# A change to a kernel

A Trainium2 kernel in raw Bass. Each change is traced through the code before it is run; then its result is given, and at the end why.

## The inputs

From the reference program:

~~~python
kernel_name = 'mk_adaln_ffn_d4_seqx_r4_2f38bd'
~~~

The reference program's inputs, by name, type and shape:

~~~text
x: float32 [32, 64, 1024]
cond_128: float32 [32, 128]
fside_S_0: float32 [64]
L0_cond_W0: float32 [128, 128]
L0_cond_b0: float32 [128]
L0_cond_W1: float32 [128, 128]
L0_cond_b1: float32 [128]
L0_cond_W2: float32 [128, 8]
L0_cond_b2: float32 [8]
L0_cond_weight: float32 [8, 64, 64, 1]
L0_cond_bias_k: float32 [8, 64]
L0_ffn_route_w: float32 [8, 1024]
L0_ffn_A: float32 [8, 16, 1024]
L0_ffn_Bw: float32 [8, 1024, 16]
L1_cond_weight: float32 [64, 16, 9]
L1_cond_c_weight: float32 [64, 128]
L1_ffn_weight: float32 [1024, 1024]
L1_ffn_bias: float32 [1024]
L2_cond_weight: float32 [64, 16, 9]
L2_cond_c_weight: float32 [64, 128]
L2_ffn_base_w: float32 [1024, 1024]
L2_ffn_base_b: float32 [1024]
L2_ffn_A: float32 [64, 1024]
L2_ffn_B: float32 [16, 1024, 64]
L2_ffn_router_w: float32 [16, 1024]
L3_cond_W0: float32 [128, 128]
L3_cond_b0: float32 [128]
L3_cond_W1: float32 [128, 128]
L3_cond_b1: float32 [128]
L3_cond_W2: float32 [128, 8]
L3_cond_b2: float32 [8]
L3_cond_weight: float32 [8, 64, 64, 1]
L3_cond_bias_k: float32 [8, 64]
L3_ffn_gate_w: float32 [1024, 8]
L3_ffn_up_w: float32 [1024, 2048]
L3_ffn_down_w: float32 [2048, 1024]
L3_ffn_fc1_w: float32 [1024, 512]
L3_ffn_fc2_w: float32 [512, 1024]
L3_ffn_expert_w: float32 [512, 512]
L3_ffn_ln_gamma: float32 [1024]
L3_ffn_ln_beta: float32 [1024]
~~~

## The kernel

This version passes the check below. Parts that the changes do not touch are left out, as marked.

~~~python
from contextlib import ExitStack
import concourse.bass as bass
from concourse import mybir
F32 = mybir.dt.float32
F32R = mybir.dt.float32r
ALU = mybir.AluOpType
ACT = mybir.ActivationFunctionType
AX = mybir.AxisListType
P = 128
BATCH, CH, D = 32, 64, 1024
NT = BATCH * CH // P
KC = D // P
HALF = D // 2
QC = HALF // P
COND = 128
NK = 8
TAPS, PAD, GROUPS = 9, 4, 4
GI = CH // GROUPS
E0, R0 = 8, 16
# ... lines 20 to 27 left out
PACK = [("cT", BATCH), ("w0_0", P), ("w0_1", P), ("w1_0", P), ("w1_1", P), ("w2_0", NK), ("w2_1", NK), ("b0_0", 1), ("b0_1", 1),
        ("b1_0", 1), ("b1_1", 1), ("cw", 2 * CH)]
KR = BATCH + NK
# ... lines 31 to 50 left out
class Scope:
# ... lines 52 to 57 left out
    def banks(self, name, n):
        return [self.ctx.enter_context(self.nc.psum_tensor(f"{name}{i}", [P, HALF], F32)) for i in range(n)]
# ... lines 60 to 62 left out
    def sems(self, names):
        return [self.semaphore(n) for n in names.split()]
# ... lines 65 to 69 left out
    def clear(self):
        numbers = sorted(sem.num for sem in self.owned)
# ... lines 72 to 121 left out
LEAD = 8
SLOTS = LEAD + 1
LAG0 = 5
XS = 4
TURN_AT = {s: LEAD + s - 4 for s in range(4, 4 + NT - LEAD)}
# ... lines 127 to 130 left out
def turning(t):
    return t % 2 if t < LEAD else 0
def first_buffers(nc):
    def at(name, address, shape, dt=F32):
        return place(nc, UPPER, name, address, shape, dt)
    names = {"pack": at("cond_pack", 198592, [P, sum(n for _, n in PACK)]), "rows": at("cond_rows", 201376, [BATCH, 2 * NK + 2 * CH])}
    names["agg"] = at("mix_sums", 128960, [2 * BATCH, CH * CH])
    free = 162336
    for name, shape in (("bk", [KR, P + CH]), ("h0", [P, 2 * BATCH]), ("h1", [P, 2 * BATCH]), ("lg", [BATCH, 2, NK]), ("ex", [BATCH, 2, NK]),
                        ("att", [BATCH, 2, KR]), ("m", [BATCH, 2]), ("z", [BATCH, 2]), ("rz", [BATCH, 2]), ("attT", [KR, 2 * BATCH]),
                        ("ctx12", [BATCH, 2 * CH]), ("bias3", [BATCH, CH]), ("scb", [P, KC]), ("den", [P, KC]), ("quo", [P, KC]),
# ... lines 142 to 150 left out
    names["hp"] = at("h_in", 224096, [P, SLOTS, P + E0])
    names["h"], names["wh"], names["whT"] = at("h_mixed", 190656, [P, P + E0]), at("wh", 191200, [P, P]), at("whT", 191712, [P, P])
    names["small"] = at("l0_small", 192224, [P, 24])
    return names
def phase_first(nc, K, A, SC):
    with ExitStack() as ctx:
        s_ = Scope(nc, ctx)
        buf = first_buffers(nc)
        pack, rows, agg, bk, h0, h1, lg, ex, att, m2, z, rz, attT, ctx12, bias3, scb, den, quo, scb127, tmp, xT, hp, h, wh, whT, small = [
            buf[n] for n in ("pack rows agg bk h0 h1 lg ex att m z rz attT ctx12 bias3 scb den quo scb127 tmp xT hp h wh whT small").split()]
        kern, wa, wb, X, Xs = K["kern"], K["l0_wa"], K["l0_wb"], K["X"] + [buf["X"]], K["Xs"] + [buf["Xs"]]
        x = K["y1T"][:].rearrange("p t k j -> p t (k j)")
        raw = x[:, LEAD:LEAD + KC, :]
        cut, at_ = {}, 0
        for name, n in PACK:
            cut[name] = pack[:, at_:at_ + n]
            at_ += n
# ... lines 168 to 173 stand in the diff
        (pm,) = s_.banks("pmix", 1)
        po = s_.banks("po", 2)
        pv = s_.banks("pv", 2)
        in_mm, mid_mm = (pm, pv[0]), (po[0], po[1])
        (pack_loaded, rows_loaded, kern_loaded, att_zeroed, ident_zeroed, ident_made, ones_made, desc_made, zeroed, edges, ctx_mm, ctx_out,
         mlp, gelus, mlp_step, exps, att_turned, bias_mm, bias0_out, bias3_out, agg_mm, agg_out, suma_mm, suma_out,
         w_step, rounded, turned, taken, scb_turned, scb_out) = s_.sems(
            "pack_loaded rows_loaded kern_loaded att_zeroed ident_zeroed ident_made ones_made desc_made mats_zeroed edges_zeroed ctx_mm "
            "ctx_out mlp_mm gelus mlp_step exps att_turned bias_mm bias0_out bias3_out agg_mm agg_out suma_mm suma_out "
            "w_step w_rounded w_turned w_taken scb_turned scb_out")
# ... lines 184 to 192 stand in the diff
        fc1T = A["fc1T"].rearrange("(l p) h -> p l h", p=P)
        block = s_.block()
        @block.sync
        def _(sp):
# ... lines 197 to 214 stand in the diff
                    sp.wait_ge(x1_made, 2 * (s + 1))
                    sp.dma_start(SC["x1"][s], x[:, s, :]).then_inc(x1_stored[s % 4], 16)
                    for c in SPLIT_AT.get(s, ()):
                        sp.wait_ge(turned, 2 * (c + 1))
                        x_in(LEAD + c)
                t = s if s < AHEAD else s - 1
                if s != AHEAD:
                    sp.wait_ge(x1_stored[t % 4], 16 * (t // 4 + 1))
                    if t >= XS:
                        sp.wait_ge(conv_done, 2 * (t - XS + 1))
                    elif t == XS - 1:
                        sp.wait_ge(h_mm, LEAD)
# ... lines 227 to 229 left out
        def _(pool):
            pool.memset(att[:], 0.0).then_inc(att_zeroed, 1)
            pool.memset(K["ident"][:], 0.0).then_inc(ident_zeroed, 1)
            pool.memset(K["ones"][:], 1.0).then_inc(ones_made, 1)
# ... lines 234 to 239 left out
            pool.wait_ge(ctx_out, 1)
            for i in range(2):
                pool.dma_start(SC["ctx"][i], ctx12[:, i * CH:(i + 1) * CH]).then_inc(stored_ctx, 16)
            pool.wait_ge(bias3_out, 1)
            pool.dma_start(SC["bias3"], bias3[:]).then_inc(stored_bias, 16)
            pool.wait_ge(agg_out, 8)
            for i in range(2):
                pool.dma_start(SC["mats"][i], agg[i * BATCH:(i + 1) * BATCH, :]).then_inc(stored_agg, 16)
            pool.wait_ge(zeroed, 1)
            pool.wait_ge(stored_agg, 32)
            src = SC["mats"][0].rearrange("(t b) (i o) -> b i t o", b=2, i=CH)
            for b in range(2):
                half = slice(b * CH, (b + 1) * CH)
                pool.dma_start(K["mats0"][half, :, half], src[b]).then_inc(mats_loaded, 16)
# ... lines 254 to 256 left out
            pool.wait_ge(h_mm, LEAD + 1)
            pool.dma_start(K["fcA"][:], fc1T[:, :, 0:4 * P]).then_inc(K["fc_loaded"], 16)
            pool.wait_ge(h_mm, LEAD + 3)
            pool.dma_start(K["exp"][:], A["L3_ffn_expert_w"].rearrange("(l p) m -> p l m", p=P)).then_inc(K["fc_loaded"], 16)
            pool.wait_ge(h_mm, NT)
# ... lines 262 to 267 left out
        def _(pe):
            def turn_x(t):
                pe.wait_ge(x_loaded[t % LEAD], 16 * (t // LEAD + 1))
                if t == 0:
                    pe.wait_ge(ident_made, 1)
                if t == LEAD:
                    pe.wait_ge(taken, 2 * KC)
                for i in range(2):
                    if t >= 1:
                        pe.wait_ge(xT_made, 2 * (t - 1) + i + 1)
                    for j in range(4):
                        k = 4 * i + j
                        last = pe.transpose(pt[i][:, j * P:(j + 1) * P], x[:, t, k * P:(k + 1) * P], K["ident"][:])
# ... lines 281 to 289 stand in the diff
                last.then_inc(h_mm, 1)
            def weight(c):
                pe.wait_ge(rounded, c + 1)
                for i in range(2):
                    if c:
                        pe.wait_ge(taken, 2 * (c - 1) + i + 1)
                    else:
                        pe.wait_ge(xT_made, 2 * LEAD)
                    for j in range(4):
                        k = 4 * i + j
                        last = pe.transpose(pt[i][:, j * P:(j + 1) * P], raw[:, c, k * P:(k + 1) * P], K["ident"][:])
                    last.then_inc(turned, 1)
            def turn_scales():
                for c in range(KC):
                    pe.transpose(pv[c // 4][:, (c % 4) * P:(c % 4 + 1) * P], scb127[:, c:c + 1].to_broadcast([P, P]),
                                 K["ident"][:]).then_inc(scb_turned, 1)
            def conv(t, b):
                if b == 0:
                    if t == 0:
                        pe.wait_ge(K["taps_loaded"], 16 * 4)
                        pe.wait_ge(scb_out, 2)
                    pe.wait_ge(X_loaded[t % XS], 16 * KC * (t // XS + 1))
                    pe.wait_ge(Xs_made, 2 * (t + 1))
                if t >= 1:
                    pe.wait_ge(y_made, 2 * (t - 1) + b + 1)
                conv_windows(pe, pv[b][:], K["taps"][0], X[t % XS], Xs[t % XS], b).then_inc(conv_done, 1)
            def early_latent(n):
                if n == 0:
                    pe.wait_ge(K["fc_loaded"], 16 * 4)
                    pe.wait_ge(xT_made, 2 * NT)
                for l in range(NLAT):
                    last = pe.matmul(pt[n][:], K["fcA"][:, l, n * P:(n + 1) * P], K["exp"][:, l, :], start=l == 0, stop=l == NLAT - 1)
                last.then_inc(early_mm, 1)
            pe.wait_ge(pack_loaded, 16)
# ... lines 324 to 365 stand in the diff
                if s < NT:
                    pe.wait_ge(hp_made, s + 1)
                    if s >= 1:
                        pe.wait_ge(route, RS * (s - 1) + 1)
                        pe.wait_ge(whT_made, s)
# ... lines 371 to 376 stand in the diff
                if s in HEAD_AT:
                    head(HEAD_AT[s])
                if s == LAG0 - 2:
                    turn_scales()
                if s in TURN_AT:
                    turn_x(TURN_AT[s])
                for c in SPLIT_AT.get(s, ()):
                    weight(c)
                if 0 <= s - 1 < NT:
# ... lines 386 to 391 stand in the diff
                        pe.matmul(po[i][:], whT[:], wb[:, i * HALF:(i + 1) * HALF], start=True, stop=True).then_inc(o_mm, 1)
                if s < NT:
                    pe.wait_ge(wh_made, s + 1)
                    if s >= 1:
                        pe.wait_ge(whT_made, s)
                    pe.transpose(pm[:, 2 * P:3 * P], wh[:], K["ident"][:]).then_inc(wh_turned, 1)
                if NT <= s < NT + EARLY:
                    early_latent(s - NT)
        @block.scalar
        def _(act):
            def turned_x(t):
                for i in range(2):
                    act.wait_ge(xT_mm, 2 * t + i + 1)
                    if t >= 2 and i == 0:
                        act.wait_ge(h_mm, t if t > LEAD else t - 1)
                    act.copy(xT[turning(t)][:, 4 * i:4 * i + 4, :], pt[i][:].rearrange("k (p o) -> k p o", p=4)).then_inc(xT_made, 1)
            def head_out(t):
                act.wait_ge(h_mm, t + 1)
# ... lines 410 to 444 stand in the diff
                t = s - LAG0 + 1
                if 0 <= t < NT:
                    act.wait_ge(X_loaded[t % XS], 16 * KC * (t // XS + 1))
                    if t >= XS:
                        act.wait_ge(conv_done, 2 * (t - XS + 1))
                    if t == 0:
                        act.wait_ge(edges, 2 * XS)
                    shift_windows(act, Xs[t % XS], X[t % XS], Xs_made)
                if s in TURN_AT:
                    turned_x(TURN_AT[s])
                for c in SPLIT_AT.get(s, ()):
                    for i in range(2):
                        act.wait_ge(turned, 2 * c + i + 1)
                        act.copy(K["cbT"][:, 4 * i:4 * i + 4, c * P:(c + 1) * P],
                                 pt[i][:].rearrange("p (k o) -> p k o", k=4)).then_inc(taken, 1)
                if s < NT:
                    act.wait_ge(wh_turned, s + 1)
                    if s >= 1:
                        act.wait_ge(o_mm, 2 * s)
                    act.copy(whT[:], pm[:, 2 * P:3 * P]).then_inc(whT_made, 1)
                t = {NT - 1: NT - 2, NT + 1: NT - 1}.get(s)
                if t:
                    act.wait_ge(x1_stored[t % 4], 16 * (t // 4 + 1))
                    act.wait_ge(conv_done, 2 * (t - XS + 1))
                    load_windows(act, SC["x1"], t, X[t % XS], X_loaded[t % XS], range(1, KC, 2))
                n = s - NT - 1
                if 0 <= n < EARLY:
                    act.wait_ge(early_mm, n + 1)
                    act.wait_ge(m_mm, NT)
                    act.copy(K["g_out"][:, n, :], pt[n][:]).then_inc(early_out, 1)
# ... lines 475 to 478 left out
        def _(dve):
# ... lines 480 to 490 left out
            def weight_round(c):
                dve.tensor_scalar(raw[:, c, :], raw[:, c, :], quo[:, c:c + 1], ROUND, ALU.mult, ALU.add).then_inc(w_step, 1)
                dve.wait_ge(w_step, W0 + QUOTS + c + 2)
                dve.tensor_scalar(raw[:, c, :], raw[:, c, :], ROUND, None, ALU.subtract).then_inc(rounded, 1)
            def conv_out(t, b):
                dve.wait_ge(conv_done, 2 * t + b + 1)
# ... lines 497 to 499 left out
                dve.tensor_tensor(K["y1T"][:, t, :, b * CH:(b + 1) * CH], pv[b][:].rearrange("k (p c) -> k p c", p=KC),
# ... lines 501 to 508 left out
            dve.tensor_tensor(ctx12[:], pv[1][0:BATCH, 0:2 * CH], fside, ALU.add).then_inc(ctx_out, 1)
            dve.wait_ge(mlp, 6)
            dve.tensor_tensor(lg[:].rearrange("b i k -> b (i k)"), pm[0:BATCH, 0:2 * NK], b2, ALU.add).then_inc(mlp_step, 1)
            dve.wait_ge(mlp_step, 1)
            dve.tensor_reduce(m2[:].unsqueeze(2), lg[:], AX.X, ALU.max).then_inc(mlp_step, 1)
            dve.wait_ge(mlp_step, 2)
            dve.tensor_tensor(lg[:], lg[:], m2[:].unsqueeze(2).to_broadcast([BATCH, 2, NK]), ALU.subtract).then_inc(mlp_step, 1)
            dve.wait_ge(exps, 1)
            dve.tensor_reduce(z[:].unsqueeze(2), ex[:], AX.X, ALU.add).then_inc(mlp_step, 1)
            dve.wait_ge(mlp_step, 4)
            dve.reciprocal(rz[:], z[:]).then_inc(mlp_step, 1)
            dve.wait_ge(mlp_step, 5)
            dve.wait_ge(att_zeroed, 1)
# ... lines 522 to 527 stand in the diff
                dve.tensor_copy(K["bias0"][half, :], pm[half, 0:BATCH].rearrange("o (t b) -> o b t", b=2)[:, b]).then_inc(bias0_out, 1)
            dve.tensor_copy(bias3[:], pm[0:BATCH, 2 * CH:3 * CH]).then_inc(bias3_out, 1)
            edge(Xs[XS - 1])
# ... lines 531 to 540 stand in the diff
                t = s - LAG0
                if t >= 0:
                    conv_out(t, 0)
                if s < NT:
                    at = RS * s
                    dve.wait_ge(m_mm, s + 1)
                    dve.scalar_tensor_tensor(out=h[:], in0=K["sumA"][:], scalar=K["bias0"][:, s:s + 1], in1=pm[:, 0:P + E0],
                                             op0=ALU.mult, op1=ALU.add).then_inc(route, 1)
                    dve.wait_ge(route, at + 1)
                    logits = h[:, P:P + E0]
                    dve.tensor_reduce(m, logits, AX.X, ALU.max).then_inc(route, 1)
                    dve.wait_ge(route, at + 2)
                    dve.scalar_tensor_tensor(out=key, in0=logits, scalar=m, in1=K["desc"][:, E2 - E0:E2], op0=ALU.is_ge,
                                             op1=ALU.mult).then_inc(route, 1)
                    dve.wait_ge(route, at + 3)
                    dve.tensor_reduce(kmax, key, AX.X, ALU.max).then_inc(route, 1)
                    dve.wait_ge(route, at + 4)
                    dve.tensor_scalar(gain, key, kmax, m, ALU.is_equal, ALU.mult).then_inc(route, 1)
                    dve.wait_ge(route, at + 5)
                    if s >= 1:
# ... lines 561 to 566 stand in the diff
                    conv_out(t, 1)
                    dve.wait_ge(y_made, 2 * (t + 1))
                    dve.tensor_reduce(K["top"][:, t, :].unsqueeze(2), K["y1T"][:, t, :, :], AX.X, ALU.max,
                                      apply_absolute_value=True).then_inc(topped, 1)
                if s == LAG0 - 1:
                    dve.wait_ge(scb_turned, KC)
                    for i in range(2):
                        dve.tensor_copy(K["scb_row"][:, i * HALF:(i + 1) * HALF], pv[i][:]).then_inc(scb_out, 1)
                if 0 <= s - 1 < NT:
                    slot = x[:, s - 1, :]
                    for i in range(2):
                        dve.wait_ge(o_mm, 2 * (s - 1) + i + 1)
                        half = slice(i * HALF, (i + 1) * HALF)
                        dve.tensor_tensor(slot[:, half], po[i][:], slot[:, half], ALU.add).then_inc(x1_made, 1)
            dve.wait_ge(topped, NT)
            dve.wait_ge(scb_out, 2)
def conv_windows(pe, out, taps, x, xs, b):
    rows = out.rearrange("k (p c) -> k p c", p=KC)
    for g in range(GROUPS):
        cols = rows[:, :, g * GI:(g + 1) * GI]
        pe.matmul(cols, x[:, b * GROUPS + g, :], taps[0][:, g, :], start=True, stop=False)
        last = pe.matmul(cols, xs[:, b * GROUPS + g, :], taps[1][:, g, :], start=False, stop=True)
    return last
def load_windows(sp, dram, t, dst, sem, parts=range(KC)):
    view = dram.rearrange("t (n c) (p k) -> t p c n k", n=2 * GROUPS, p=KC)
    for p in parts:
        sp.dma_start(dst[p * GI:(p + 1) * GI, :, :], view[t, p]).then_inc(sem, 16)
def shift_windows(act, xs, x, sem):
    act.copy(xs[0:CH, :, 0:P - 1], x[0:CH, :, 1:P]).then_inc(sem, 1)
    act.copy(xs[CH:P, :, 1:P], x[CH:P, :, 0:P - 1]).then_inc(sem, 1)
# ... lines 597 to 611 left out
def l0_buffers(s_):
# ... lines 613 to 617 left out
    names["l0_wb"] = s_.sb("l0_wb", [P, D])
    names["taps0"] = [s_.sb(f"taps0{i}", [P, GROUPS, P]) for i in range(2)]
    names["bias0"], names["sumA"] = s_.sb("bias0", [P, NT]), s_.sb("sumA", [P, P + E0])
    s_.sb("l0_locals", [P, SMALL - NT - P - E0 + 4 * D + D])
    names["l0_wa"] = s_.sb("l0_wa", [P, KC, P + E0])
# ... lines 623 to 632 left out
def l1_buffers(s_):
# ... lines 634 to 646 left out
    names["pf"], names["pv"] = s_.banks("pf", 2), s_.banks("pw", 2)
    return names
def phase_l1(nc, K, A, SC, s_, buf, ahead):
    y, X, Xs = K["y1T"], K["X"], K["Xs"]
    base_hi, base_lo = K["l2_base"]
    x1, x2, bias, y2, stage, mag, peak, row, tmp, pf, pv, pt, pb, pg = [buf[n] for n in (
        "x1 x2 bias y2 stage mag peak row tmp pf pv pt pb pg").split()]
# ... lines 654 to 658 left out
    (bias_loaded, base_loaded, kept, mag_made, peaked, turned, quoted, spread, scaled, rounded, z_hi, z_lo, f_mm, xb, x2_part, x2_made,
     Xs_made, conv_done, y2_made, base_rounded, base_rest, g_mm, g_out) = s_.sems(
# ... lines 661 to 672 left out
    def shift_tile(act, t):
        act.wait_ge(X_loaded[t % 3], 16 * KC * (t // 3 + 1))
        if t >= 3:
            act.wait_ge(conv_done, 2 * (t - 2))
        shift_windows(act, Xs[t % 3], X[t % 3], Xs_made)
    def conv_half(pe, t, b):
        if b == 0:
            pe.wait_ge(X_loaded[t % 3], 16 * KC * (t // 3 + 1))
            pe.wait_ge(Xs_made, 2 * (t + 1))
        if t >= 1:
            pe.wait_ge(y2_made, 2 * (t - 1) + b + 1)
        conv_windows(pe, pv[b][:], K["taps"][1], X[t % 3], Xs[t % 3], b).then_inc(conv_done, 1)
# ... lines 685 to 687 left out
    def conv_out_half(dve, t, b):
        dve.wait_ge(conv_done, 2 * t + b + 1)
# ... lines 690 to 693 left out
        dve.tensor_tensor(y2[:, t % 2, :, b * CH:(b + 1) * CH], pv[b][:].rearrange("k (p c) -> k p c", p=KC),
# ... lines 695 to 698 left out
    def sync(sp):
        sp.dma_start(bias[:], A["L1_ffn_bias"].partition_broadcast(P)).then_inc(bias_loaded, 16)
# ... lines 701 to 706 left out
        def windows_in(t):
            sp.wait_ge(x2_stored[t % 2], 16 * (t // 2 + 1))
            if t >= 3:
                sp.wait_ge(conv_done, 2 * (t - 2))
            load_windows(sp, SC["x2"], t, X[t % 3], X_loaded[t % 3])
        for s in range(NT):
# ... lines 713 to 715 left out
            if 0 <= t < KC:
                if t:
                    sp.wait_ge(base_rest, t)
                sp.dma_start(stage[:], A["l2_base"][:, t, :]).then_inc(base_loaded, 16)
# ... lines 720 to 729 left out
    def gpsimd(pool):
        ahead["tables"](pool)
# ... lines 732 to 745 left out
    def scalar(act):
        def high(t):
# ... lines 748 to 750 left out
            act.copy(z[t][0][:], y[:, t, :, :]).then_inc(z_hi, 1)
# ... lines 752 to 759 left out
        def latent_out(n):
            act.wait_ge(g_mm, n + 1 - EARLY)
            act.wait_ge(g_stored[n % 2], 16 * (n // 2))
            act.copy(gout[:, n % 2, :], pg[n % 2][:]).then_inc(g_out, 1)
# ... lines 764 to 780 left out
        for s in range(2, NT):
# ... lines 782 to 801 left out
            if 0 <= k < KC:
                act.wait_ge(base_loaded, 16 * (k + 1))
                act.wait_ge(z_lo, k + 1)
                act.copy(base_hi[:, k, :], stage[:]).then_inc(base_rounded, 1)
# ... lines 806 to 814 left out
    def vector(dve):
# ... lines 816 to 859 left out
        def scaled_out(t, h):
            half = slice(h * HALF, (h + 1) * HALF)
# ... lines 862 to 869 left out
        def residual(t, h):
            half = slice(h * HALF, (h + 1) * HALF)
# ... lines 872 to 948 left out
    def tensor(pe):
# ... lines 950 to 965 left out
        def product(t, h):
            if t >= 1:
                pe.wait_ge(x2_part, 2 * (t - 1) + h + 1)
            for k in range(KC):
                last = split_product(pe, pf[h][:], [v[:, k, :] for v in z[t]],
                                     [K["cbT"][:, k, h * HALF:(h + 1) * HALF]], k == 0, k == KC - 1)
# ... lines 972 to 1029 left out
    return dict(sync=sync, gpsimd=gpsimd, scalar=scalar, vector=vector, tensor=tensor, conv=conv, conv_out=conv_out,
                shift_tile=shift_tile, store_y2=store_y2, turned=turned, peaked=peaked, scaled=scaled, conv_done=conv_done,
                y2_made=y2_made, y2_stored=y2_stored, x2_stored=x2_stored, x2_made=x2_made, x2_part=x2_part, base_rest=base_rest, f_mm=f_mm, y2=y2)
def l2_buffers(nc, s_):
# ... lines 1034 to 1072 left out
    names["rT"] = [both(f"pair_rT{i}", (LAST, TABLES)[i], [P, HALF], 4 * HALF) for i in range(2)]
# ... lines 1074 to 1080 left out
    names["ea"], names["tr"], names["po"] = s_.banks("l2_ea", 2), s_.banks("l2_tr", 2), s_.banks("l2_po", 4)
# ... lines 1082 to 1095 left out
def l3_buffers(nc, s_):
# ... lines 1097 to 1103 left out
    names["x3b"], names["act_f"] = at("l3_x3b", slot(0), [P, 2, D]), at("hidden", slot(5), [P, 2, HALF])
# ... lines 1105 to 1114 left out
    names["pu"] = s_.ctx.enter_context(nc.psum_tensor("pu", [P, 4 * HALF], F32))
    names["pd"] = [s_.banks(f"pd{v}_", 2) for v in range(2)]
    return names
def phase_l2(nc, K, A, SC, s_, buf, first, prior):
    B, B_raw, y2s, y2, war, blank, lg, below, every, pos, expert_of, ids, G, Gd, res, brow, brow_raw, bias_tmp, val, taken, pick = [buf[n] for n in (
        "B B_raw y2s y2 war blank lg below every pos expert_of ids G Gd res brow brow_raw bias_tmp val taken pick").split()]
    half_tmp, rT, eo, x3, d, mats, bias3, y3, y3h, y, y_raw, ea, tr, po = [buf[n] for n in (
        "half_tmp rT eo x3 d mats bias3 y3 y3h y y_raw ea tr po").split()]
# ... lines 1123 to 1129 left out
    po = [po[0:2], po[2:4]]
    out_banks = [ea, po[1]]
    py = [ea, tr]
# ... lines 1133 to 1137 left out
    (war_loaded, tables_step, blank_stored, r_mm, routed_out, y2_hi, y2_lo, base_mm, x3p_made, bias_zeroed, bias_loaded, bias_hi, bias_lo,
     ones_cut, gate_hi, gate_lo, ids_made, route, exps, rank_mm, val_stored, B_top, B_half, B_rest) = s_.sems(
        "l2_war_loaded route_tables blank_stored router_mm router_out y2_hi y2_lo base_mm x3_base l2_bias_zeroed l2_bias_loaded l2_bias_hi "
        "l2_bias_lo ones_cut gate_hi gate_lo pair_ids route_step exp_done rank_mm pairs_stored l2_B_top l2_B_half l2_B_rest")
    (row_ids, twice, tr_mm, r_hi, r_lo, eo_mm, eo_act, eo_dve, mats_zeroed, d_first, x3_made, y_mm, y3_made, y3_hi, y3_lo) = s_.sems(
        "row_ids pair_twice pair_turned rT_hi rT_lo expert_mm expert_out_act expert_out_dve mats3_zeroed delta_first x3_made y3_mm y3_made "
        "y3_hi y3_lo")
    def chunk(c):
        return slice(c * HALF, (c + 1) * HALF)
    def rows_of(g):
        return min(4, NEXP - 4 * g)
    def load_war(act):
        act.dma_start(war[:], A["l2_war"]).then_inc(war_loaded, 16)
# ... lines 1151 to 1153 left out
    def first_y2_high(act):
        for c in range(2):
            act.wait_ge(y_loaded[c], 16)
            act.copy(y2s[0][:, chunk(c)], y2[:, chunk(c)]).then_inc(y2_hi, 1)
# ... lines 1158 to 1180 left out
    def router_out(act, t):
# ... lines 1182 to 1186 left out
        act.copy(lg[:, t, :], ea[t % 2][:, R2:R2 + E2]).then_inc(routed_out, 1)
        act.copy(res[:, t, :], ea[t % 2][:, 0:R2]).then_inc(routed_out, 1)
    def all_expert_rows(eng):
        for b, sem in enumerate(eo_stored):
            eng.wait_ge(sem, 16 * len(range(b, NEXP, 4)))
# ... lines 1192 to 1195 left out
    def sync(sp):
# ... lines 1197 to 1209 left out
        def B_in(q):
            sp.dma_start(B_raw[:, 2 * q:2 * q + 2, :], A["l2_B"][:, 2 * q:2 * q + 2, :]).then_inc(B_loaded[q // 2], 16)
# ... lines 1212 to 1224 left out
        sp.wait_ge(prior["conv_done"], 2 * (NT - 2))
        for row in (brow_raw[0:1, :], brow_raw[BR - 1:BR, :], bias_tmp[BR - 1:BR, :]):
            sp.dma_start(row, A["L2_ffn_base_b"].partition_broadcast(1)).then_inc(bias_loaded, 16)
# ... lines 1228 to 1243 left out
        sp.wait_ge(prior["conv_done"], 2 * (NT - 1))
# ... lines 1245 to 1299 left out
    def gpsimd(pool):
        pool.wait_ge(prior["base_rest"], KC)
        pool.memset(brow_raw[:], 0.0).then_inc(bias_zeroed, 1)
        pool.wait_ge(prior["conv_done"], 2 * NT)
# ... lines 1304 to 1336 left out
    def scalar(act):
        def y2_high(t, c):
            act.wait_ge(y_loaded[c], 16 * (t + 1))
            act.wait_ge(base_mm, 2 * (t - 1) + c + 1)
            act.copy(y2s[0][:, chunk(c)], y2[:, chunk(c)]).then_inc(y2_hi, 1)
        def B_split(e):
# ... lines 1343 to 1348 left out
            act.copy(half_tmp[R2:P, :], B_raw[R2:P, e, :]).then_inc(B_half, 1)
            act.copy(B[0:R2, e, :], B_raw[0:R2, e, :]).then_inc(B_top, 1)
        def pair_rows_twice(g):
# ... lines 1352 to 1355 left out
            act.copy(Gd[:, g % 2, 0:n, :, :], G[:, g % 3, 0:n, 0:R2].unsqueeze(2).to_broadcast([P, n, 2, R2])).then_inc(twice, 1)
        def r_high(g):
# ... lines 1358 to 1361 left out
            act.copy(rT[g % 2][0][:, 0:n], tr[g % 2][:, 0:n]).then_inc(r_hi, 1)
        def expert_out(i):
# ... lines 1364 to 1366 left out
            act.copy(eo[i % 4][:, 0:HALF], out_banks[i % 2][0][:]).then_inc(eo_act, 1)
# ... lines 1368 to 1375 left out
        act.wait_ge(K["l2_loaded"], 16)
        act.copy(K["gate_s"][:, :, 0, :], K["gate"][:]).then_inc(gate_hi, 1)
        act.copy(K["ones_r"][:], K["ones"][:]).then_inc(ones_cut, 1)
# ... lines 1379 to 1382 left out
        act.copy(brow[:], brow_raw[:]).then_inc(bias_hi, 1)
# ... lines 1384 to 1389 left out
        act.activation(ex[:], ex[:], ACT.Exp).then_inc(exps, 1)
        act.wait_ge(route, 11)
        act.activation(e2[:], e2[:], ACT.Exp).then_inc(exps, 1)
# ... lines 1393 to 1416 left out
        for s in range(9):
# ... lines 1418 to 1420 left out
            for t in mixed_tiles(s):
                act.wait_ge(y3_made, 2 * (t + 1))
                if t < NT // 2:
# ... lines 1424 to 1427 left out
                    act.copy(y[0][:, :, cols], y_raw[:, :, cols]).then_inc(y3_hi, 1)
                else:
                    if NT // 2 + 2 <= t < NT - 2:
                        act.wait_ge(y3_stored[t % 2], 32 * ((t - NT // 2) // 2))
                    act.copy(y3h[y3_slot(t)][:], y3[y3_slot(t)][:]).then_inc(y3_hi, 1)
# ... lines 1433 to 1440 left out
    def vector(dve):
# ... lines 1442 to 1444 left out
        def base_out(t):
# ... lines 1446 to 1449 left out
            for h in range(2):
                dve.tensor_tensor(x3[t][:, chunk(h)], po[t % 2][h][:], x3[t][:, chunk(h)], ALU.add).then_inc(x3p_made, 1)
# ... lines 1452 to 1454 left out
        def spread(small):
            return small.unsqueeze(2).to_broadcast([P, NT, E2])
# ... lines 1457 to 1549 left out
        def expert_out(i):
# ... lines 1551 to 1553 left out
            dve.tensor_copy(eo[i % 4][:, HALF:D], out_banks[i % 2][1][:]).then_inc(eo_dve, 1)
# ... lines 1555 to 1642 left out
    def tensor(pe):
        def base_part(t, k, h):
            return split_product(pe, po[t % 2][h][:], [v[:, k * P:(k + 1) * P] for v in y2s],
# ... lines 1646 to 1659 left out
        def base_bias(t):
# ... lines 1661 to 1663 left out
            for h in range(2):
                last = pe.matmul(po[t % 2][h][:], K["ones_r"][0:BR, :], brow[:, chunk(h)], start=False, stop=True)
# ... lines 1666 to 1692 left out
        def expert_tile(i):
# ... lines 1694 to 1700 left out
            for h in range(2):
                for part in range(2):
                    last = pe.matmul(out_banks[i % 2][h][:], rT[g % 2][part][:, n * P:(n + 1) * P],
                                     B[:].rearrange("p e o -> p (e o)")[:, bass.ds(at + h * HALF, HALF)], start=part == 0, stop=part == 1)
# ... lines 1705 to 1756 left out
    return dict(sync=sync, gpsimd=gpsimd, scalar=scalar, vector=vector, tensor=tensor, y_ready=y_ready, y3_stored=y3_stored,
                x3b_stored=x3b_stored, x3p_made=x3p_made, y3_made=y3_made,
                ahead=dict(war=load_war, y2_load=load_first_y2, y2_high=first_y2_high, y2_low=first_y2_low, tables=make_tables,
# ... lines 1760 to 1765 left out
def phase_l3(nc, K, A, SC, out, s_, buf, prior):
    HT = NT // 2
    TOK = HT * P
    NB = TOK // HALF
# ... lines 1770 to 1776 left out
    pu = [pu_all[:, q * HALF:(q + 1) * HALF] for q in range(2 * NB)]
# ... lines 1778 to 1780 left out
    up_hi, up_lo, dn_hi, dn_lo, up_mm, relu, squared, h_hi, h_lo, dn_mm, added = s_.sems(
        "up_hi up_lo down_hi down_lo up_mm relu squared hid_hi hid_lo down_mm added")
    g_mm, gT_made, g_turned, g_out, topped, g_summed = s_.sems(
        "gate_mm gateT_made gate_turned gate_out gate_topped gate_summed")
    gamma_loaded, eps_set, centred, ssq_made, rooted, inverted, weighed, out_made = s_.sems(
# ... lines 1786 to 1788 left out
    def first_raw(sp, i):
        sp.dma_start(raw[i][:], tile_of(A["up"], i)).then_inc(up_loaded[i], 16)
    def mixed_stored(eng):
        for sem in x3b_stored:
            eng.wait_ge(sem, 16 * NT // 4)
        for sem in y3_stored:
            eng.wait_ge(sem, 32 * NT // 4)
    def first_up_hi(act, i):
        act.wait_ge(up_loaded[i], 16)
        act.copy(up[i][0][:], raw[i][:]).then_inc(up_hi, 1)
# ... lines 1799 to 1820 left out
    def sync(sp):
        for stored in K["g_stored"]:
            sp.wait_ge(stored, 16 * KC // 2)
        def pair(g, j, u, lat, asked=False):
            ups, downs, c = (SC["g2"], A["fc2"], 2 * j - NINT) if lat else (A["up"], A["down"], 2 * j)
# ... lines 1826 to 1831 left out
        for half in range(2):
            for r in range(2):
                pair(NPAIR * half + r, r, r, False, asked=half == 0 and r == 0)
            if half == 0:
                sp.wait_ge(y3_stored[1], 32 * NT // 4)
                sp.dma_start(gamma[:], A["L3_ffn_ln_gamma"].partition_broadcast(P)).then_inc(gamma_loaded, 16)
# ... lines 1838 to 1842 left out
    def gpsimd(pool):
        def load_y(g):
            for sem in y3_stored:
                pool.wait_ge(sem, 32 * NT // 4)
            for n in range(NB):
                pool.wait_ge(up_mm, Q * (g + 1) - NB + 1 + n)
                for part in range(2):
                    cols = slice(n * HALF, (n + 1) * HALF)
                    pool.dma_start(y[part][:, :, cols], SC["y3"][part][:, :, cols]).then_inc(y_loaded[n], 16)
        def add_beta(half):
            for sem in x3b_stored:
                pool.wait_ge(sem, 16 * NT // 4)
            for T in range(HT * half, HT * (half + 1)):
                pool.dma_start(tile_of(SC["x3b"], T), A["L3_ffn_ln_beta"].partition_broadcast(P), accum_op=ALU.add).then_inc(beta_added[half], 16)
# ... lines 1857 to 1872 left out
    def scalar(act):
        def up_part(g, i):
            act.wait_ge(up_loaded[i], 16 * (g + 1))
            act.wait_ge(up_mm, Q * g + (ORDER.index(NB * i + NB - 1 if i else 1) + 1 if isinstance(g, int) and g == 1 else NB * (i + 1)))
            act.copy(up[i][0][:], raw[i][:]).then_inc(up_hi, 1)
        def dn_part(u, use, i):
            act.wait_ge(dn_loaded[u][i], 16 * use)
            act.copy(dn[u][i][0][:], raw[i][:]).then_inc(dn_hi, 1)
# ... lines 1881 to 1896 left out
        def body(g, u, use, half, front, back, lat=False, lat_back=False, first=False, end=False):
# ... lines 1898 to 1910 left out
            def turn_gate(n):
# ... lines 1912 to 1914 left out
                act.copy(gT[:, n * HALF:(n + 1) * HALF], pd[n][0][0:2 * EG, :]).then_inc(gT_made, 1)
# ... lines 1916 to 1918 left out
            for k, q in enumerate(ORDER if opening else range(Q)):
                i, cols = q // NB, slice((q % NB) * HALF, (q % NB + 1) * HALF)
# ... lines 1921 to 1925 left out
                if lat:
                    act.copy(hid[u][0][:, i, cols], pu[q]).then_inc(h_hi, 1)
                else:
# ... lines 1929 to 1934 left out
                    act.copy(hid[u][0][:, i, cols], act_f[:, k % 2, :]).then_inc(h_hi, 1)
# ... lines 1936 to 1944 left out
    def vector(dve):
# ... lines 1946 to 1949 left out
        def add(g, t, half, lat_back, first, end):
            dve.wait_ge(dn_mm, HT * g + 2 * (t + 1) if end else HT * (g + 1) + t + 1)
            T = HT * half + t
            for h in range(2):
                part, bank = acc[:, t, h * HALF:(h + 1) * HALF], pd[t % 2][h][:]
# ... lines 1955 to 1991 left out
        def body(g, u, use, half, front, back, lat=False, lat_back=False, first=False, end=False):
# ... lines 1993 to 2010 left out
            for k, q in enumerate(ORDER if opening else range(Q)):
                if front:
                    i, cols = q // NB, slice((q % NB) * HALF, (q % NB + 1) * HALF)
# ... lines 2014 to 2026 left out
    def tensor(pe):
# ... lines 2028 to 2032 left out
        def upward(g, q, half):
# ... lines 2034 to 2037 left out
            for k in range(KC):
                last = split_product(pe, pu[q], [w[:, k * P:(k + 1) * P] for w in up[i]],
                                     [v[:, k, n * HALF:(n + 1) * HALF] for v in y], k == 0, k == KC - 1)
            last.then_inc(up_mm, 1)
        def downward(g, u, t):
# ... lines 2043 to 2047 left out
            for h in range(2):
                for i in range(2):
                    last = split_product(pe, pd[t % 2][h][:], [w[:, i, t * P:(t + 1) * P] for w in hid[v]],
                                         [w[:, h * HALF:(h + 1) * HALF] for w in dn[v][i]], i == 0, i == 1)
            last.then_inc(dn_mm, 1)
        def downward_both(g, t):
# ... lines 2054 to 2060 left out
            for h in range(2):
                for n in range(4):
                    v, i = n // 2, n % 2
                    last = split_product(pe, pd[t % 2][h][:], [w[:, i, t * P:(t + 1) * P] for w in hid[v]],
                                         [w[:, h * HALF:(h + 1) * HALF] for w in dn[v][i]], n == 0, n == 3)
            last.then_inc(dn_mm, 2)
        def body(g, u, use, half, front, back, lat=False, lat_back=False, first=False, end=False):
# ... lines 2068 to 2070 left out
            def gate_block(n):
                y_there(pe, n, half)
                for k in range(KC):
                    cols = slice(n * HALF, (n + 1) * HALF)
# ... lines 2075 to 2118 left out
def build(nc, A, out):
    SC = {}
    for name, shape in (("bias3", (BATCH, CH)), ("g", (NLAT, P, KC, P)), ("x1", (NT, P, D)), ("x2", (NT, P, D)),
                        ("y2T", (NT, P, D)), ("x3b", (NT, P, D))):
        SC[name] = nc.dram_tensor("scratch_" + name, shape, F32).ap()
    SC["ctx"] = [nc.dram_tensor(f"scratch_ctx{i}", (BATCH, CH), F32).ap() for i in range(2)]
    SC["mats"] = [nc.dram_tensor(f"scratch_mats{i}", (BATCH, CH * CH), F32).ap() for i in range(2)]
    SC["y3"] = [nc.dram_tensor(f"scratch_y3_{part}", (P, KC, NT // 2 * P), F32).ap() for part in ("hi", "lo")]
    SC["pairs"] = nc.dram_tensor("scratch_pairs", ((NEXP + 1) * P, RW), F32).ap()
    SC["eo"] = nc.dram_tensor("scratch_expert_out", (PAIRS, D), F32).ap()
    SC["g2"] = SC["g"].rearrange("c p k j -> c p (k j)")
    with ExitStack() as ctx:
        s = Scope(nc, ctx)
        K = dict(ident=s.sb("ident", [P, P]))
        with ExitStack() as shared:
            K["ones"] = Scope(nc, shared).sb("ones", [P, P])
        K["ones_r"], K["desc"], K["gate"] = s.sb("ones_r", [P, P], F32R), s.sb("desc", [P, E2]), s.sb("gate", [P, KC, EG])
        K["gate_s"] = s.sb("gate_pair", [P, KC, 2, EG], F32R)
        with ExitStack() as shared:
# ... lines 2138 to 2144 stand in the diff
        K["setup_stored"] = s.sems("ctx_stored bias3_stored agg_stored setup_kept mats0_loaded")
        with ExitStack() as shared:
            K["kern"] = Scope(nc, shared).sb("mix_kernels", [KR, CH * CH])
        with ExitStack() as shared:
            K.update(persistent_buffers(Scope(nc, shared)))
        with ExitStack() as shared:
            K.update(l0_buffers(Scope(nc, shared)))
# ... lines 2152 to 2158 stand in the diff
        z_one = [place(nc, UPPER, f"z_one_{part}", 194496 + 4 * D * i, [P, KC, P], F32R) for i, part in enumerate(("hi", "lo"))]
        with ExitStack() as both:
            s23 = Scope(nc, both)
            with ExitStack() as shared:
                buf1 = l1_buffers(Scope(nc, shared)) | {"z_one": z_one}
            with ExitStack() as shared:
                buf2 = l2_buffers(nc, Scope(nc, shared))
            buf3 = l3_buffers(nc, s23) | low3
            K["y"], K["y_raw"] = buf2["y"], buf2["y_raw"]
            first, prior = {}, {}
            two = phase_l2(nc, K, A, SC, s23, buf2, first, prior)
            three = phase_l3(nc, K, A, SC, out, s23, buf3, two)
            first.update(three["first"])
            prior.update(phase_l1(nc, K, A, SC, s23, buf1, two["ahead"]))
# ... lines 2173 to 2201 left out
def lay_out(i):
# ... lines 2203 to 2221 left out
    a["cond_rows"] = c(np.tile(np.concatenate([b2, fside])[None, :], (BATCH, 1)))
    bk = [np.asarray(i[f"L{L}_cond_bias_k"]) for L in "03"]
    kern = [np.asarray(i[f"L{L}_cond_weight"])[..., 0].transpose(0, 2, 1).reshape(NK, CH * CH) for L in "03"]
    a["bias_k"] = np.zeros((KR, P + CH), np.float32)
    a["bias_k"][0:NK, 0:P] = np.concatenate([bk[0], bk[0]], axis=1)
    a["bias_k"][BATCH:KR, P:] = bk[1]
    a["mix_kernels"] = np.zeros((KR, CH * CH), np.float32)
    a["mix_kernels"][0:NK], a["mix_kernels"][BATCH:KR] = kern
# ... lines 2230 to 2241 left out
    wa = np.concatenate([np.asarray(i["L0_ffn_A"]).reshape(E0 * R0, D), np.asarray(i["L0_ffn_route_w"])])
    a["l0_wa"] = chunks(feat(wa).T)
    a["l0_wb"] = c(feat(np.asarray(i["L0_ffn_Bw"]).transpose(0, 2, 1))).reshape(P, D)
# ... lines 2245 to 2256 left out
def kernel(**inputs):
# ... lines 2258 to 2268 left out
    return np.asarray(result).reshape(BATCH, CH, KC, P).transpose(0, 1, 3, 2).reshape(BATCH, CH, D)
~~~

## The check

Each version is built for the chip and then run in the instruction-level simulator with its race detector on. The run must end, and the outputs must be finite and agree with the reference within bounds. A version can fail by a data race, a semaphore race, a deadlock, NaN or inf, wrong values, a read of memory that it has not written, or a refusal by the build. The simulator fills memory that was never written with NaN and refuses most reads of bytes that still belong to an earlier tile. The race detector takes semaphore waits and drains, with what follows from them, as order. Queue order serves between TensorE's matmuls and transposes, except in the row-tile case below; on another engine it does not order a compute instruction's write after an earlier compute instruction's read, whatever the distance. It also counts as data races, when nothing orders them, two engines on one PSUM bank and 32-partition quadrant, reads included; two matmuls from different row tiles of one tiling mode into one bank and quadrant; and two Pool instructions in which different Q7 cores both read or both write the same 16 partitions, the cores being counted from each operand's start partition. A wait on an engine's compute instruction covers its earlier compute instructions. Most reads of SBUF or PSUM bytes last written under another tensor's name are refused, padding included.

## Change 1, to the kernel above

~~~diff
--- before.py
+++ after.py
@@ -168,6 +168,7 @@
         b2, fside = rows[:, 0:2 * NK], rows[:, 2 * NK:2 * NK + 2 * CH]
         bk0, bk3 = bk[:, 0:P], bk[:, P:P + CH]
         m, kmax = small[:, 0:1], small[:, 1:2]
+        tables = small[:, 2:4]
         key, gain = small[:, 8:16], small[:, 16:24]
         pt = s_.banks("pt", 2)
         (ph,) = s_.banks("ph", 1)
@@ -184,9 +185,9 @@
         stored_ctx, stored_bias, stored_agg, kept, mats_loaded = K["setup_stored"]
         w_loaded, x_loaded = s_.slot_sems("w_loaded", 4), s_.slot_sems("x_loaded", LEAD)
         x1_stored, X_loaded = s_.slot_sems("x1_stored", 4), s_.slot_sems("X_loaded", XS)
-        (xT_mm, xT_made, h_mm, hp_made, m_mm, route, wh_made, wh_turned, whT_made, o_mm, x1_made, Xs_made, conv_done,
+        (xT_mm, xT_made, h_mm, hp_made, m_mm, tabled, route, wh_made, wh_turned, whT_made, o_mm, x1_made, Xs_made, conv_done,
          y_made, topped, early_mm, early_out) = s_.sems(
-            "xT_mm xT_made h_mm hp_made m_mm route_step wh_made wh_turned whT_made o_mm x1_made Xs_made conv_done "
+            "xT_mm xT_made h_mm hp_made m_mm tabled route_step wh_made wh_turned whT_made o_mm x1_made Xs_made conv_done "
             "y1_made y1_topped early_mm early_out")
         RS = 6
         W0 = KC + 1
@@ -197,18 +198,17 @@
             def x_in(t):
                 sp.dma_start(x[:, t, :], A["x"][t]).then_inc(x_loaded[t % LEAD], 16)
             sp.dma_start(pack[:], A["cond_pack"]).then_inc(pack_loaded, 16)
+            x_in(0)
             sp.dma_start(rows[:], A["cond_rows"]).then_inc(rows_loaded, 16)
-            x_in(0)
+            x_in(1)
             sp.dma_start(bk[:], A["bias_k"]).then_inc(kern_loaded, 16)
             sp.dma_start(kern[:], A["mix_kernels"]).then_inc(kern_loaded, 16)
-            for t in range(1, 4):
+            for t in range(2, LEAD):
                 x_in(t)
             for c in range(4):
                 sp.dma_start(raw[:, 2 * c:2 * c + 2, :],
                              A["L1_ffn_weight"][2 * c * P:2 * (c + 1) * P, :].rearrange("(c p) d -> p c d", p=P)).then_inc(w_loaded[c], 16)
-            for t in range(4, LEAD):
-                x_in(t)
-            for dst, src, sem in K["kept_loads"][2:]:
+            for dst, src, sem in K["kept_loads"][1:]:
                 sp.dma_start(dst, src).then_inc(sem, 16)
             for s in range(NT + 1):
                 if s < NT:
@@ -281,9 +281,7 @@
                     last.then_inc(xT_mm, 1)
             def head(t):
                 pe.wait_ge(xT_made, 2 * (t + 1))
-                if t == 0:
-                    pe.wait_ge(K["l0_loaded"], 32)
-                else:
+                if t:
                     pe.wait_ge(hp_made, t)
                 for k in range(KC):
                     last = pe.matmul(ph[:, 0:P + E0], xT[turning(t)][:, k, :], wa[:, k, :], start=k == 0, stop=k == KC - 1)
@@ -324,42 +322,43 @@
             for i in range(2):
                 pe.matmul(in_mm[i][:, 0:BATCH], cut[f"w0_{i}"], cut["cT"], start=True, stop=True).then_inc(mlp, 1)
             pe.matmul(pv[1][0:BATCH, 0:2 * CH], cut["cT"], cut["cw"], start=True, stop=True).then_inc(ctx_mm, 1)
-            turn_x(0)
             for i in range(2):
                 pe.wait_ge(gelus, i + 1)
                 pe.matmul(mid_mm[i][:, 0:BATCH], cut[f"w1_{i}"], h0[:, i * BATCH:(i + 1) * BATCH],
                           start=True, stop=True).then_inc(mlp, 1)
-            head(0)
+            turn_x(0)
             for i in range(2):
                 pe.wait_ge(gelus, 2 + i + 1)
                 pe.matmul(pm[0:BATCH, i * NK:(i + 1) * NK], h1[:, i * BATCH:(i + 1) * BATCH],
                           cut[f"w2_{i}"], start=True, stop=True).then_inc(mlp, 1)
-            turn_x(1)
-            head(1)
-            turn_x(2)
+            pe.wait_ge(ones_made, 1)
+            pe.wait_ge(K["wa_loaded"], 16)
+            pe.wait_ge(ctx_out, 1)
+            for k in range(KC):
+                last = pe.matmul(pv[1][:, 2 * P:3 * P + E0], K["ones"][:], wa[:, k, :], start=k == 0, stop=k == KC - 1)
+            last.then_inc(suma_mm, 1)
             pe.wait_ge(mlp_step, 7)
             for i in range(2):
                 pe.transpose(pv[0][0:KR, i * BATCH:(i + 1) * BATCH], att[:, i, :], K["ident"][0:BATCH, 0:BATCH]).then_inc(mlp, 1)
-            head(2)
+            turn_x(1)
             pe.wait_ge(att_turned, 1)
             pe.wait_ge(kern_loaded, 32)
             pe.matmul(pm[:, 0:BATCH], bk0, attT[:, 0:BATCH], start=True, stop=True).then_inc(bias_mm, 1)
             pe.matmul(pm[0:BATCH, 2 * CH:3 * CH], attT[:, BATCH:], bk3, start=True, stop=True).then_inc(bias_mm, 1)
-            turn_x(3)
-            for c in range(8):
-                if c >= 2:
-                    pe.wait_ge(agg_out, c - 1)
-                pe.matmul(po[c % 2][0:2 * BATCH, :], attT[:], kern[:, c * HALF:(c + 1) * HALF], start=True, stop=True).then_inc(agg_mm, 1)
-            for t in range(3, LEAD):
-                if t + 1 < LEAD:
-                    turn_x(t + 1)
+            for n in range(4):
+                for c in (2 * n, 2 * n + 1):
+                    if c >= 2:
+                        pe.wait_ge(agg_out, c - 1)
+                    pe.matmul(po[c % 2][0:2 * BATCH, :], attT[:], kern[:, c * HALF:(c + 1) * HALF], start=True,
+                              stop=True).then_inc(agg_mm, 1)
+                if n % 2 == 0:
+                    head(n // 2)
+                else:
+                    turn_x(2 + n // 2)
+            for t in range(2, LEAD):
                 head(t)
-            pe.wait_ge(ones_made, 1)
-            pe.wait_ge(bias0_out, 2)
-            pe.wait_ge(bias3_out, 1)
-            for k in range(KC):
-                last = pe.matmul(pm[:, 0:P + E0], K["ones"][:], wa[:, k, :], start=k == 0, stop=k == KC - 1)
-            last.then_inc(suma_mm, 1)
+                if t + 2 < LEAD:
+                    turn_x(t + 2)
             for s in range(NT + LAG0):
                 if s >= LAG0:
                     conv(s - LAG0, 0)
@@ -371,6 +370,8 @@
                     else:
                         pe.wait_ge(mats_loaded, 32)
                         pe.wait_ge(suma_out, 1)
+                        pe.wait_ge(bias0_out, 2)
+                        pe.wait_ge(bias3_out, 1)
                     pe.matmul(pm[:, 0:P + E0], K["mats0"][:, s, :], hp[:, s % SLOTS, :], start=True, stop=True).then_inc(m_mm, 1)
                 if s >= LAG0:
                     conv(s - LAG0, 1)
@@ -386,6 +387,7 @@
                     pe.wait_ge(whT_made, s)
                     if s == 1:
                         pe.wait_ge(agg_out, 8)
+                        pe.wait_ge(K["wb_loaded"], 16)
                     for i in range(2):
                         if s >= 2:
                             pe.wait_ge(x1_made, 2 * (s - 2) + i + 1)
@@ -410,35 +412,38 @@
                 if t >= SLOTS:
                     act.wait_ge(m_mm, t - SLOTS + 1)
                 act.copy(hp[:, t % SLOTS, :], ph[:, 0:P + E0]).then_inc(hp_made, 1)
-            for dst, src, sem in K["kept_loads"][:2]:
+            for dst, src, sem in K["kept_loads"][:1]:
                 act.dma_start(dst, src).then_inc(sem, 16)
+            act.wait_ge(ones_made, 1)
+            act.activation(tables[:, 0:1], K["ones"][:, 0:1], ACT.Gelu).then_inc(tabled, 1)
             act.wait_ge(pack_loaded, 16)
             for i in range(2):
                 act.wait_ge(mlp, i + 1)
                 act.activation(h0[:, i * BATCH:(i + 1) * BATCH], in_mm[i][:, 0:BATCH], ACT.Gelu,
                                bias=cut[f"b0_{i}"]).then_inc(gelus, 1)
-            turned_x(0)
             for i in range(2):
                 act.wait_ge(mlp, 2 + i + 1)
                 act.activation(h1[:, i * BATCH:(i + 1) * BATCH], mid_mm[i][:, 0:BATCH], ACT.Gelu,
                                bias=cut[f"b1_{i}"]).then_inc(gelus, 1)
-            head_out(0)
+            act.activation(tables[:, 1:2], K["ones"][:, 0:1], ACT.Exp).then_inc(tabled, 1)
+            turned_x(0)
             act.wait_ge(mlp_step, 3)
             act.activation(ex[:], lg[:], ACT.Exp).then_inc(exps, 1)
-            turned_x(1)
-            head_out(1)
-            turned_x(2)
             act.wait_ge(mlp, 8)
             act.copy(attT[:], pv[0][0:KR, 0:2 * BATCH]).then_inc(att_turned, 1)
-            head_out(2)
-            turned_x(3)
-            for c in range(8):
-                act.wait_ge(agg_mm, c + 1)
-                act.copy(agg[:, c * HALF:(c + 1) * HALF], po[c % 2][0:2 * BATCH, :]).then_inc(agg_out, 1)
-            for t in range(3, LEAD):
-                if t + 1 < LEAD:
-                    turned_x(t + 1)
+            turned_x(1)
+            for n in range(4):
+                for c in (2 * n, 2 * n + 1):
+                    act.wait_ge(agg_mm, c + 1)
+                    act.copy(agg[:, c * HALF:(c + 1) * HALF], po[c % 2][0:2 * BATCH, :]).then_inc(agg_out, 1)
+                if n % 2 == 0:
+                    head_out(n // 2)
+                else:
+                    turned_x(2 + n // 2)
+            for t in range(2, LEAD):
                 head_out(t)
+                if t + 2 < LEAD:
+                    turned_x(t + 2)
             for s in range(NT + LAG0 - 1):
                 if s in HEAD_AT:
                     head_out(HEAD_AT[s])
@@ -522,6 +527,8 @@
             for i in range(2):
                 dve.tensor_tensor(att[:, i, i * BATCH:i * BATCH + NK], ex[:, i, :], rz[:, i:i + 1].to_broadcast([BATCH, NK]),
                                   ALU.mult).then_inc(mlp_step, 1)
+            dve.wait_ge(suma_mm, 1)
+            dve.tensor_copy(K["sumA"][:], pv[1][:, 2 * P:3 * P + E0]).then_inc(suma_out, 1)
             dve.wait_ge(bias_mm, 2)
             for b in range(2):
                 half = slice(b * CH, (b + 1) * CH)
@@ -531,10 +538,8 @@
             for c in range(KC):
                 weight_top(c)
             weight_scales()
-            for c in range(KC):
+            for c in range(KC - 2):
                 weight_round(c)
-            dve.wait_ge(suma_mm, 1)
-            dve.tensor_copy(K["sumA"][:], pm[:, 0:P + E0]).then_inc(suma_out, 1)
             dve.wait_ge(desc_made, E2)
             dve.wait_ge(suma_out, 1)
             for s in range(NT + LAG0):
@@ -561,6 +566,8 @@
                         dve.wait_ge(wh_turned, s)
                     dve.tensor_tensor(wh[:].rearrange("p (e r) -> p e r", e=E0), h[:, 0:P].rearrange("p (e r) -> p e r", e=E0),
                                       gain.unsqueeze(2).to_broadcast([P, E0, R0]), ALU.mult).then_inc(wh_made, 1)
+                if s < 2:
+                    weight_round(KC - 2 + s)
                     dve.wait_ge(wh_made, s + 1)
                     dve.sem_inc(route, 1)
                 if t >= 0:
@@ -2138,7 +2145,7 @@
             K["y1T"] = Scope(nc, shared).sb("y1T", [P, NT, KC, P])
         low3 = l3_low_buffers(nc)
         K["l2_base"] = s.split("l2_base", [P, KC, D])
-        K["taps_loaded"], K["l0_loaded"], K["l2_loaded"] = s.sems("taps_loaded l0_weights_loaded l2_weights_loaded")
+        K["taps_loaded"], K["wa_loaded"], K["wb_loaded"], K["l2_loaded"] = s.sems("taps_loaded l0_wa_loaded l0_wb_loaded l2_weights_loaded")
         K["x3b_loaded"] = s.slot_sems("x3b_loaded")
         K["g_stored"] = s.slot_sems("g_stored")
         K["out_stored"], K["fc_loaded"] = s.sems("out_stored fc_loaded")
@@ -2152,7 +2159,7 @@
         with ExitStack() as shared:
             K.update(latent_buffers(Scope(nc, shared)))
         K["taps"], K["ctx"] = [K["taps0"], K["taps1"]], [K["ctx1"], K["ctx2"]]
-        K["kept_loads"] = [(K["l0_wa"][:], A["l0_wa"], K["l0_loaded"]), (K["l0_wb"][:], A["l0_wb"], K["l0_loaded"])]
+        K["kept_loads"] = [(K["l0_wa"][:], A["l0_wa"], K["wa_loaded"]), (K["l0_wb"][:], A["l0_wb"], K["wb_loaded"])]
         K["kept_loads"] += [(K["taps"][c][i][:], A["taps"][c, i], K["taps_loaded"]) for c in range(2) for i in range(2)]
         K["kept_loads"] += [(K["gate"][:], A["gate"], K["l2_loaded"])]
         phase_first(nc, K, A, SC)
~~~

### Trace

1. The diff, hunk by hunk.
   - `tables = small[:, 2:4]`: a new view of `small`.
   - Semaphores: `tabled` is added; `l0_loaded` is split into `wa_loaded` and `wb_loaded`.
   - SP: load order changes, and `wb` moves to SP through `kept_loads[1:]`.
   - PE `head`: the wait on `l0_loaded` goes.
   - PE prologue: the sumA product moves from `pm` to `pv[1][:, 256:392]`, and `turn_x`, `head` and the eight agg products are interleaved anew.
   - PE main loop: waits on `bias0_out`, `bias3_out` at s = 0 and `wb_loaded` at s = 1.
   - ACT: two table-warming activations and a new order of `turned_x`, `head_out` and agg copies.
   - DVE: the sumA copy moves up; only 6 `weight_round` calls stay ahead of the loop, and the last two enter it under `if s < 2:`.
   - `build`: semaphores and `kept_loads` follow.

2. `tables` is columns 2 and 3 of `small`. `m, kmax` are columns 0 and 1, `key` 8:16, `gain` 16:24. No bytes are shared. The source `K["ones"][:, 0:1]` is written by Pool under `ones_made`, and ACT has `act.wait_ge(ones_made, 1)` in front of the first warming call. The second follows on the same queue. Both write separate columns, so nothing is left to order. Nothing printed waits on `tabled`, which does no harm.

3. Are `wa` and `wb` in place before use? The first reader of `wa` is now the sumA product, behind `pe.wait_ge(K["wa_loaded"], 16)`; `head(0)` comes later on PE. `wb` is first read at s = 1, after `pe.wait_ge(K["wb_loaded"], 16)`. One DMA adds 16 to each. The taps still have four DMAs for the wait of 64. This closes.

4. Does the sumA product disturb `pv[1]`? The earlier user is the ctx product into `pv[1][0:BATCH, 0:2 * CH]`, read by DVE with `ctx_out`. PE has `pe.wait_ge(ctx_out, 1)` before sumA, so no bank meeting occurs. Columns 256 to 391 fit the 512 of a bank. DVE reads them after `suma_mm` 1. The next PE write to `pv[1]` is `turn_scales` at s = LAG0 - 2 = 3, after PE waited `suma_out` 1 at s = 0. DVE issues ctx_out before it waits for `mlp` 6, so the PE wait has a source. Closed.

5. `pm` loses sumA. Its prologue users are `in_mm[0]`, the w2 products, and the bias products at columns 0:32 and 128:192. The bias products follow `mlp_step` 7, hence after DVE's read into `lg`. At s = 0 the first `m_mm` product overwrites `pm[:, 0:136]`; the new waits `bias0_out` 2 and `bias3_out` 1 cover both DVE reads. Closed.

6. `po` and `pv[0]`: agg 0 and 1 overwrite `mid_mm`, whose ACT reads give `gelus` 3 and 4, awaited before the w2 products. Agg c waits `agg_out` c - 1: c = 2 waits 1, c = 7 waits 6. The att transposes into `pv[0]` follow `gelus` 2. The identity is awaited in `turn_x(0)`, ahead of them.

7. Can the interleave lock? PE order: turn 0, w2, sumA, att, turn 1, bias, agg 0 and 1, head 0, agg 2 and 3, turn 2, agg 4 and 5, head 1, agg 6 and 7, turn 3, head 2, turn 4, ... ACT runs the matching order. `turned_x(2)` waits `h_mm` 1 (head 0, done earlier), `turned_x(3)` waits 2 (head 1), `turned_x(4)` waits 3 (head 2, ahead of turn 4). `head(1)` waits `hp_made` 1 from `head_out(0)`, which ACT issues after agg 0 and 1. `turn_x(7)` comes after head 5 on both. The end is head 6, head 7. No cycle here. The x loads for t = 0 to 7 are all issued at the start.

8. DVE loop. `weight_round(6)` and `(7)` wait `w_step` for W0 + QUOTS + c + 2 in the same order as before, so the counts hold. `SPLIT_AT` is in left-out lines; `weight(c)` waits `rounded` c + 1 in any case.

9. The indentation of that hunk matters. The code after the change reads, at the depth of `if s < NT:`,
   `if s < 2:` / `weight_round(KC - 2 + s)` / `dve.wait_ge(wh_made, s + 1)` / `dve.sem_inc(route, 1)`.
   The two old lines keep their depth and now belong to `if s < 2:`. Does `route` still reach 6 per trip with `RS = 6`? Increments inside `if s < NT:` are h, m, key, kmax, gain: five. The sixth is `dve.sem_inc(route, 1)`.

10. Running it by hand:
   - s = 0: `at` = 0, route goes 1 to 5, `sem_inc` makes 6.
   - s = 1: `at` = 6, route 7 to 11, then 12.
   - s = 2: `at` = 12, route 13 to 17, waits 13 to 17 met; no `sem_inc`, route stays 17.
   - s = 3: `at` = 18. The h product makes route 18. Then `dve.wait_ge(route, at + 1)` asks for 19.
   
   Could anything else raise it? Every printed increment of `route` is on DVE, in this loop, behind that wait; PE only waits on it. The value stays 18.

11. Is s = 3 reached? Its h product needs `m_mm` 4. PE at s = 3 waits `hp_made` 4 (given), `route` 13 (given at s = 2) and `whT_made` 3. The chain wh, `wh_turned`, `whT` for s = 2 needs `wh_made` 3, given by DVE. The o product for s = 2 needs `x1_made` 2 * 1, from DVE's tail of trip 2. So DVE gets to trip 3 and stands. PE then waits for `wh_made` 4, and ACT for `wh_turned` 4; SP and the stores stop too.

12. Does the lost wait on `wh_made` make a race earlier? At s = 2 the wh product reads `gain` and `h`; the next trip's write of `h` waits only `m_mm` 4. PE issues that product at s = 3 after `whT_made` 3, which follows ACT's wait on `wh_turned` 3 and so PE's wait on `wh_made` 3. Through `m_mm` 4 the order DVE needs is carried, so the write of `h` at s = 3 is ordered. No race precedes the stop.

13. Forecast: the prologue rearrangement holds on the printed lines, while the `sem_inc` swallowed by `if s < 2:` leaves `route` at 18 against a wait for 19 on every schedule. A hang on DVE at s = 3 should come first.

Verdict before the run: it deadlocks (chance of passing: 2 in 100).

### Result

The version deadlocked.

~~~text
DeadlockException: Deadlock detected!
simulate(): machine quiescent with 9 timeline(s) still parked — deadlock:
  Core 0: DVE waits for an instruction of its own.
  The program has branches, so an instruction said to be still to come may never run.
  Core 0: DVE is stuck at I-1796 (TensorReduce, kernel.py:556): route_step (Sem171) is 18 and must be >= 19. DVE I-1796 (TensorReduce, kernel.py:556) would add 1, but DVE is stuck at it; 63 more instructions would add to it.
  Core 0: PL is stuck at I-314 (DMACopy, kernel.py:258): h_mm (Sem167) is 8 and must be >= 9. PE I-732 (Matmult, kernel.py:287) would add 1, but comes 46 instructions after I-673, where PE is stuck; 7 more instructions would add to it.
  Core 0: SP is stuck at I-105 (DMACopy, kernel.py:216): x1_made (Sem176) is 4 and must be >= 6. DVE I-1807 (TensorTensor, kernel.py:587) would add 1, but comes 6 instructions after I-1796, where DVE is stuck; 27 more instructions would add to it.
  Core 0: ACT is stuck at I-1453 (EventSemaphore, just before kernel.py:469): wh_turned (Sem173) is 3 and must be >= 4. PE I-674 (Matmult, kernel.py:399) would add 1, but comes 1 instruction after I-673, where PE is stuck; 12 more instructions would add to it.
  Core 0: PE is stuck at I-673 (EventSemaphore, just before kernel.py:399): wh_made (Sem172) is 3 and must be >= 4. DVE I-1805 (TensorTensor, kernel.py:567) 
~~~

## Trying a fix

Step 10 found this fault: the message's `route_step` 18 against 19 at DVE's TensorReduce is its trip s = 3, where `at` is 18. The repair must run the `wh_made` wait and `sem_inc` in every trip below NT, with only `weight_round` under `s < 2`.

~~~diff
--- before.py
+++ after.py
@@ -567,6 +567,6 @@
                     dve.tensor_tensor(wh[:].rearrange("p (e r) -> p e r", e=E0), h[:, 0:P].rearrange("p (e r) -> p e r", e=E0),
                                       gain.unsqueeze(2).to_broadcast([P, E0, R0]), ALU.mult).then_inc(wh_made, 1)
-                if s < 2:
-                    weight_round(KC - 2 + s)
+                    if s < 2:
+                        weight_round(KC - 2 + s)
                     dve.wait_ge(wh_made, s + 1)
                     dve.sem_inc(route, 1)
~~~

With `if s < 2:` nested in `if s < NT:`, each trip adds six to `route`, so trip 3 starts at 18 and its h product makes 19. The two late rounds keep their `w_step` order. `turn_scales` now relies on the `route` wait of 13 to cover `weight_scales`, which precedes the loop. Left-out `SPLIT_AT` is the main risk: a weight wanted in trip 0 could lock, but that is unlikely. Chance of passing: 90 in 100.

The patched version passed the check.

The run confirms the nesting: both lines run again in all NT trips, and the simulator finds no second fault; the patched version was not run on a chip. The patch cures the fault, adds no extra order and gives up nothing of the change. In the forecast, "relies on the `route` wait of 13" is too late: PE's wait for `route` 1 at s = 1 already covers `weight_scales`. Its remark on `SPLIT_AT` guessed at left-out lines.

## Why change 1 failed

The code's own arithmetic decides: targets built from `RS * s` hold only if each trip below NT adds `RS` to `route`. Before the change `sem_inc` stood directly in the body of `if s < NT:`, so it ran with the five `then_inc` increments. On a chip (not run) the wait could not be met either; the Trainium skill's page on debugging hangs lists unsatisfiable semaphore waits as a cause of hangs.

The trace in hindsight. Steps 9 and 10 decided it. Step 11 says the o product for s = 2 "needs `x1_made` 2 * 1", which is false: PE issues it in trip 3, where `2 * (s - 2) + i + 1` gives 3 and 4. Its conclusion stands, since DVE's tail of trip 2 supplies 4. Step 8 left `SPLIT_AT` open. The pass of the patched version settles in the simulator the doubts about the prologue order, the sumA move to `pv[1]`, the split load semaphores and the late `weight_round` calls, all of which that version keeps. The trace named no second fault.

To carry over. When a conditional is inserted into a loop body whose semaphore targets use a fixed stride per trip, check which unchanged lines below it now fall under the condition, and recount the increments for the first trip where it is false.
